# A change to a kernel

A Trainium2 kernel in raw Bass. Each change is traced through the code before it is run; then its result is given, and at the end why.

## The inputs

From the reference program:

~~~python
kernel_name = 'mk_conv_preact_d1_conv_nchw128_108dbe'
_drawn_inputs = setup_inputs
def setup_inputs(seed: int = 0):
    np.random.seed(seed)
    _w = jnp.asarray
    def _rec_inputs():
        import jax
        import jax.numpy as jnp
        _gk = jax.random.key(seed)
        x = -7.109e-05 + 0.9999 * jax.random.normal(jax.random.fold_in(_gk, 1), (8, 128, 256, 256), jnp.float32)
        return x
    x = _rec_inputs()
    def _L0_conv_setup():
        import jax, jax.numpy as jnp
        import numpy as np
        EPS = 1e-06
        key = jax.random.key(seed)
        kx, kw, kb = jax.random.split(key, 3)
        C = 128
        x = jax.random.normal(kx, (8, C, 256, 256), dtype=jnp.float32)
        W = jax.random.normal(kw, (C, C), dtype=jnp.float32) * (1.0 / np.sqrt(C))
        b = jax.random.normal(kb, (C,), dtype=jnp.float32) * 0.01
        return {'x': x, 'W': W, 'b': b}
    _L0_conv_all = _L0_conv_setup()
    _L0_conv_in = {k: v for k, v in _L0_conv_all.items() if k in ('W', 'b', )}
    del _L0_conv_all
    return {
        "x": x,
        "L0_conv_W": _L0_conv_in["W"],
        "L0_conv_b": _L0_conv_in["b"],
    }
def setup_inputs(seed=0):
    import zlib
    import numpy as np
    out = dict(_drawn_inputs(seed))
    spreads = {}
    factors = {'L0_conv_b': 8.0}
    for name, (base, spread) in spreads.items():
        noise = np.random.default_rng([zlib.crc32(name.encode()), seed]).standard_normal(out[name].shape)
        drawn = base * np.exp(spread * noise) if base else spread * noise
        out[name] = jnp.asarray(drawn.astype(out[name].dtype))
    for name, factor in factors.items():
        out[name] = (out[name] * factor).astype(out[name].dtype)
    return out
~~~

## The kernel

This version passes the check below.

~~~python
import numpy as np
import concourse.bass as bass
from concourse import mybir
from contextlib import ExitStack
F32 = mybir.dt.float32
BF16 = mybir.dt.bfloat16
ALU = mybir.AluOpType
ACT = mybir.ActivationFunctionType
AXIS_X = mybir.AxisListType.X
P = 128
GROUPS = 32
GN_EPS = 1e-5
NORM_EPS = 1e-6
TINY = 1e-30
SLOT = 1024
CHUNK = 128
TILES = 4
PARTS = SLOT // (TILES * CHUNK)
SPLIT = 4
ROWS = SPLIT * PARTS
BANK = 512
BUFFERS = 49
KEPT = 33
KEPT_FIRST = 8
KEPT_UNTIL = 42
PIVOT_STEP = 0
STATS_UNTIL = 58
STATS_DVE = 24
FIRST_DVE = 42
CHAIN_STEPS = 3
LAG_VAR = SPLIT
LAG_ROOT, LAG_FIT = LAG_VAR + 1, LAG_VAR + 2
LAG_SPREAD = LAG_VAR + CHAIN_STEPS
LAG_FACTOR = LAG_SPREAD + 1
LAG_OUT = LAG_SPREAD + 2
LAG_STORE = LAG_SPREAD + 3
NORM_LEAD = 1
LEAD = 3
STATS_LEAD = 2
STORE_STEPS = 1
DROP_STEPS = 2
LOAD_GAP = 0.62
CONST_COLS = {"group_avg": P, "sum_rows": ROWS * 32, "rows_bc": 1, "rows_c": 1, "norm_eps": 1}
def constants(channels):
    per = channels // GROUPS
    row = np.arange(P)
    piece = row % 32 // ROWS
    parts = {
        "group_avg": (row[:, None] // per == row[None] // per) / per,
        "sum_rows": np.tile(np.arange(32)[None] % ROWS == np.arange(ROWS)[:, None], (P, 1, 1)).reshape(P, -1),
        "rows_bc": ((piece == 1) | (piece == 2)).astype(np.float32)[:, None],
        "rows_c": (piece == 2).astype(np.float32)[:, None],
        "norm_eps": np.full((P, 1), NORM_EPS),
    }
    const = np.concatenate([parts[k].astype(np.float32) for k in CONST_COLS], axis=1)
    pick = np.zeros((P, ROWS, TILES), np.float32)
    for k in range(ROWS):
        for t in range(TILES):
            pick[(row // 32 == t) & (row % 32 % ROWS == k) & (piece < 3), k, t] = -0.5
    return const, pick.reshape(P, -1).astype(mybir.dt.np(BF16)), np.eye(P, dtype=np.float32)
def plan_statistics(slots, dve, until, free_phases):
    places = [t for t in range(until) if t % SPLIT in free_phases and t > PIVOT_STEP]
    begun = [(PIVOT_STEP, "dve", [PIVOT_STEP])]
    for d in range(dve - 1):
        step = places[d * len(places) // (dve - 1)]
        begun.append((step, "dve", [step]))
    passes = 2 * (slots - dve)
    at = [PIVOT_STEP + 1 + p * (until - PIVOT_STEP - 1) // passes for p in range(passes)]
    begun += [(at[p] + 0.5, "act", at[p:p + 2]) for p in range(0, passes, 2)]
    begun.sort()
    return Plan(begun)
class Places:
    def __init__(self, slots, kept, streamed, plan):
        self.slots = slots
        self.tenants = [[] for _ in range(BUFFERS)]
        drops = slots - len(kept)
        latest = {("stats", i): begin - STATS_LEAD for i, begin in enumerate(plan.begin)}
        latest.update({("stream", s): s - LEAD for s in streamed})
        begin = self.spaced(latest)
        span = {}
        for i in range(slots):
            if i < drops:
                span["stats", i] = begin["stats", i], plan.steps[i][-1] + DROP_STEPS
            else:
                span["stats", i] = begin["stats", i], slots + kept[i - drops] + LAG_STORE + STORE_STEPS
        for s in streamed:
            span["stream", s] = begin["stream", s], s + LAG_STORE + STORE_STEPS
        self.span = span
        self.buffer = {}
        for k in range(len(kept)):
            self.put(("stats", drops + k), k)
        for s in streamed:
            self.put(("stream", s), min(self.free("stream", s), key=lambda p: self.room(p, ("stream", s))[0]))
        for i in range(drops):
            self.put(("stats", i), max(self.free("stats", i), key=lambda p: min(self.room(p, ("stats", i)))))
        for p in range(BUFFERS):
            self.tenants[p].sort(key=lambda t: span[t][0] % slots)
    def spaced(self, latest):
        order = sorted(latest, key=lambda t: (latest[t], t))
        begin, after = dict(latest), latest[order[0]] + self.slots
        for _ in range(3):
            for tenant in reversed(order):
                begin[tenant] = after = min(latest[tenant], after - LOAD_GAP)
            after += self.slots
        return begin
    def put(self, tenant, p):
        self.buffer[tenant] = p
        self.tenants[p].append(tenant)
    def room(self, p, tenant):
        start, end = self.span[tenant]
        before, after = self.slots, self.slots
        for other in self.tenants[p]:
            o_start, o_end = self.span[other]
            gap = (o_start - start) % self.slots
            after = min(after, gap - (end - start))
            before = min(before, (self.slots - gap) % self.slots - (o_end - o_start))
        return before, after
    def free(self, kind, i):
        found = [p for p in range(BUFFERS) if min(self.room(p, (kind, i))) >= 0]
        assert found, (kind, i, self.span[kind, i])
        return found
    def turn(self, tenant, kind):
        same = sorted((t for t in self.tenants[self.buffer[tenant]] if t[0] == kind), key=lambda t: self.span[t][0])
        return same.index(tenant), len(same)
    def predecessors(self, tenant):
        mine = self.tenants[self.buffer[tenant]]
        at = mine.index(tenant)
        start = self.span[tenant][0]
        for k in range(1, len(mine) + 1):
            other = mine[at - k]
            o_start = self.span[other][0]
            yield other, -int((start - o_start) // self.slots) if other != tenant else 1
class Plan:
    def __init__(self, begun):
        self.engine = [engine for _, engine, _ in begun]
        self.begin = [steps[0] for _, _, steps in begun]
        self.steps = [steps for _, _, steps in begun]
        self.index = [self.engine[:i].count(e) for i, e in enumerate(self.engine)]
        self.bn_slots, self.act_slots = self.engine.count("dve"), self.engine.count("act")
    def at(self, step, engine):
        return [(i, p) for i, steps in enumerate(self.steps) if self.engine[i] == engine
                for p, t in enumerate(steps) if t == step]
def norm_gate_kernel(nc, x, w, bias, const, pick, ident, out):
    batches, _, pixels = x.shape
    slots = pixels // SLOT
    sets = slots // SPLIT
    others = KEPT - KEPT_FIRST
    kept_slots = list(range(KEPT_FIRST)) + [KEPT_FIRST + i * (KEPT_UNTIL - KEPT_FIRST) // others for i in range(others)]
    streamed_slots = [s for s in range(slots) if s not in kept_slots]
    drops = slots - KEPT
    assert slots * SLOT == pixels
    plan = plan_statistics(slots, STATS_DVE, STATS_UNTIL, range(3, SPLIT))
    first_plan = plan_statistics(slots, FIRST_DVE, STATS_UNTIL, range(SPLIT))
    assert len(plan.begin) == len(first_plan.begin) == slots
    places = Places(slots, kept_slots, streamed_slots, plan)
    def bn_before(n):
        return 0 if n == 0 else n * plan.bn_slots + (first_plan.bn_slots - plan.bn_slots)
    def act_before(n):
        if n == 0:
            return 0
        return n * (2 * plan.act_slots) + 2 * (first_plan.act_slots - plan.act_slots)
    with ExitStack() as ctx:
        def sb(name, shape, dt=F32):
            return ctx.enter_context(nc.sbuf_tensor(name, shape, dt))
        def ps(name, shape):
            return ctx.enter_context(nc.psum_tensor(name, shape, F32))
        def sem(name):
            return ctx.enter_context(nc.semaphore(name))
        tiles = sb("tiles", [P, BUFFERS, SLOT])
        squares = sb("squares", [P, 2, SLOT])
        scaled = sb("scaled", [P, 2, SLOT])
        unused = sb("unused", [P, 2, SLOT], mybir.dt.uint8)
        const_sb = sb("const_sb", [P, sum(CONST_COLS.values())])
        pick_sb = sb("pick_sb", [P, ROWS * TILES], BF16)
        w_t = sb("w_t", [P, P])
        bias_sb = sb("bias_sb", [P, 1])
        w_sum = sb("w_sum", [P, 1])
        bn = sb("bn", [P, 2 * plan.bn_slots, 6])
        act_sums = sb("act_sums", [P, 2, max(plan.act_slots, first_plan.act_slots)])
        gn = sb("gn", [P, 16])
        new_scalars = sb("new_scalars", [P, 4])
        norm_scalars = sb("norm_scalars", [P, 2])
        gate_shift = sb("gate_shift", [P, 1])
        out_shift = sb("out_shift", [P, 1])
        sum_sq = sb("sum_sq", [P, CHUNK])
        var = sb("var", [P, CHUNK])
        root = sb("root", [P, CHUNK])
        approx = sb("approx", [P, CHUNK])
        miss = sb("miss", [P, CHUNK])
        piece = sb("piece", [P, CHUNK], BF16)
        pieces = sb("pieces", [P, 2, CHUNK], BF16)
        factor = sum_sq
        sums_ps = ps("sums_ps", [P, 2, BANK // CHUNK, CHUNK])
        small_ps = sums_ps[:, 0, 0, 0:P]
        factor_ps = ps("factor_ps", [P, SLOT])
        proj_ps = ps("proj_ps", [P, 2, SLOT])
        at, col = {}, 0
        for name, n in CONST_COLS.items():
            at[name] = const_sb[:, col:col + n]
            col += n
        w_in = scaled[:, 0, 0:P]
        w_centred = scaled[:, 0, P:2 * P]
        ident_sb = scaled[:, 0, 2 * P:3 * P]
        bn_first = scaled[:, 1, 0:2 * first_plan.bn_slots * 6].rearrange("p (a b) -> p a b", b=6)
        neg_mean, inv_std, mean, gate_new = (new_scalars[:, i:i + 1] for i in range(4))
        consts_loaded = sem("consts_loaded")
        stats_loaded = [sem(f"stats_loaded{p}") for p in range(BUFFERS)]
        stream_loaded = {p: sem(f"stream_loaded{p}") for p in sorted({places.buffer["stream", s] for s in streamed_slots})}
        stored = [sem(f"stored{p}") for p in range(BUFFERS)]
        w_sum_ready = sem("w_sum_ready")
        w_centred_ready = sem("w_centred_ready")
        w_turned = sem("w_turned")
        w_ready = sem("w_ready")
        bn_done = sem("bn_done")
        act_done = sem("act_done")
        gn_step = sem("gn_step")
        group_mean_done = sem("group_mean_done")
        group_var_done = sem("group_var_done")
        gn_root_done = sem("gn_root_done")
        norm_scalars_set = sem("norm_scalars_set")
        gate_shift_set = sem("gate_shift_set")
        out_shift_set = sem("out_shift_set")
        normed = sem("normed")
        squared = sem("squared")
        summed = sem("summed")
        factors_spread = sem("factors_spread")
        scaled_done = sem("scaled_done")
        projected = sem("projected")
        gated = sem("gated")
        finished = sem("finished")
        sum_sq_done = sem("sum_sq_done")
        var_sum_done = sem("var_sum_done")
        var_done = sem("var_done")
        root_done = sem("root_done")
        root_sq_done = sem("root_sq_done")
        root_eps_done = sem("root_eps_done")
        approx_done = sem("approx_done")
        miss_done = sem("miss_done")
        miss_scaled = sem("miss_scaled")
        miss_squared = sem("miss_squared")
        factor_done = sem("factor_done")
        piece_a_done = sem("piece_a_done")
        rest_done = sem("rest_done")
        piece_b_done = sem("piece_b_done")
        pieces_done = sem("pieces_done")
        SUM_SQ_AFTER = 1
        GN_STEPS = 19
        GN_STEP = slots - 5
        def held_by(s):
            return places.buffer[("stats", drops + kept_slots.index(s)) if s in kept_slots else ("stream", s)]
        def place(s):
            return tiles[:, held_by(s), :]
        stores = [[s for s in range(slots) if held_by(s) == p] for p in range(BUFFERS)]
        def steps(own, before, nxt):
            return range(slots if own or nxt else LAG_STORE)
        def behind(step, lag, own, before, nxt=False):
            s = step - lag
            return s % slots if (before if s < 0 else own if s < slots else nxt) else None
        def set_behind(step, lag, b, own, before):
            if (step - lag) % SPLIT or behind(step, lag, own, before) is None:
                return None
            return b * sets + (step - lag) // SPLIT + 1
        def sums_of(s):
            return sums_ps[:, s // SPLIT % 2, 0:2, :]
        def wait_stats_data(eng, n, i):
            p = places.buffer["stats", i]
            turn, uses = places.turn(("stats", i), "stats")
            eng.wait_ge(stats_loaded[p], (n * uses + turn + 1) * 16)
            return tiles[:, p, :]
        def bn_of(of):
            return bn_first if of is first_plan else bn
        def pivot_of(of):
            return bn_of(of)[:, 0, 1:2]
        def over_periods(period, looks_ahead=False):
            for b in range(-1, batches + 1):
                ahead = {"more": b + 2 < batches} if looks_ahead else {}
                period(b, own=0 <= b < batches, before=b > 0, nxt=b + 1 < batches, **ahead)
        def columns(s):
            return slice(s * SLOT, (s + 1) * SLOT)
        def at_batch(array, b, s):
            return array[b, :, columns(s)]
        block = ctx.enter_context(nc.Block())
        @block.sync
        def _(sp):
            sp.dma_start(const_sb[:, :], const).then_inc(consts_loaded, 16)
            sp.dma_start(pick_sb[:, :], pick).then_inc(consts_loaded, 16)
            sp.dma_start(w_in, w).then_inc(consts_loaded, 16)
            sp.dma_start(ident_sb, ident).then_inc(consts_loaded, 16)
            sp.dma_start(bias_sb[:, :], bias).then_inc(consts_loaded, 16)
            def wait_item_done(n, i):
                of = first_plan if n == 0 else plan
                if of.engine[i] == "dve":
                    sp.wait_ge(bn_done, bn_before(n) + (of.index[i] + 1))
                else:
                    sp.wait_ge(act_done, act_before(n) + 2 * (of.index[i] + 1))
            def wait_buffer_free(tenant, b):
                for (kind, i), back in places.predecessors(tenant):
                    if 0 <= b - back + (kind == "stats") < batches:
                        break
                else:
                    return
                if kind == "stats" and i < drops:
                    wait_item_done(b - back + 1, i)
                else:
                    p = places.buffer[kind, i]
                    s = i if kind == "stream" else kept_slots[i - drops]
                    n = b - back if kind == "stream" else b - back + 1
                    sp.wait_ge(stored[p], (n * len(stores[p]) + stores[p].index(s) + 1) * 16)
            def load(tenant, b):
                kind, i = tenant
                p = places.buffer[tenant]
                wait_buffer_free(tenant, b)
                if kind == "stream":
                    sp.dma_start(tiles[:, p, :], at_batch(x, b, i)).then_inc(stream_loaded[p], 16)
                else:
                    s = streamed_slots[i] if i < drops else kept_slots[i - drops]
                    sp.dma_start(tiles[:, p, :], at_batch(x, b + 1, s)).then_inc(stats_loaded[p], 16)
            order = sorted(places.span, key=lambda t: (places.span[t][0], t))
            def period(b, own, before, nxt, more):
                for tenant in order:
                    start = places.span[tenant][0]
                    if (nxt if tenant[0] == "stats" else own) and (start >= 0 or not own):
                        load(tenant, b)
                for tenant in order:
                    start = places.span[tenant][0]
                    if start < 0 and (more if tenant[0] == "stats" else nxt):
                        load(tenant, b + 1)
            over_periods(period, looks_ahead=True)
            for p in range(BUFFERS):
                sp.wait_ge(stored[p], batches * len(stores[p]) * 16)
        @block.gpsimd
        def _(pool):
            def norm(b, step, s, own):
                batch = b if step + NORM_LEAD < slots else b + 1
                if s == 0:
                    pool.wait_ge(gn_step, (batch + 1) * GN_STEPS)
                    if own:
                        pool.wait_ge(normed, batch * slots)
                    nc.gpsimd.tensor_copy(norm_scalars[:, :], new_scalars[:, 0:2]).then_inc(norm_scalars_set, 1)
                    pool.wait_ge(norm_scalars_set, batch + 1)
                if s in streamed_slots:
                    turn, uses = places.turn(("stream", s), "stream")
                    pool.wait_ge(stream_loaded[held_by(s)], (batch * uses + turn + 1) * 16)
                nc.gpsimd.tensor_scalar(place(s), place(s), norm_scalars[:, 0:1], norm_scalars[:, 1:2],
                                        ALU.add, ALU.mult).then_inc(normed, 1)
            def finish(b, step, s, before):
                if s == 0:
                    if before:
                        pool.wait_ge(finished, b * slots)
                    nc.gpsimd.tensor_copy(out_shift[:, :], mean).then_inc(out_shift_set, 1)
                    pool.wait_ge(out_shift_set, b + 1)
                pool.wait_ge(gated, b * slots + step - LAG_OUT + 1)
                nc.gpsimd.tensor_scalar(place(s), place(s), 1.0, out_shift[:, 0:1],
                                        ALU.mult, ALU.add).then_inc(finished, 1)
            def correct(done):
                pool.wait_ge(approx_done, done)
                pool.wait_ge(miss_done, done)
                nc.gpsimd.tensor_tensor(miss[:, :], miss[:, :], approx[:, :], ALU.mult).then_inc(miss_scaled, 1)
                pool.wait_ge(miss_scaled, done)
                nc.gpsimd.tensor_tensor(miss[:, :], miss[:, :], approx[:, :], ALU.mult).then_inc(miss_squared, 1)
            def split_first(done):
                pool.wait_ge(piece_a_done, done)
                nc.gpsimd.tensor_tensor(factor[:, :], factor[:, :], piece[:, :], ALU.subtract).then_inc(rest_done, 1)
            def split_second(done, step):
                pool.wait_ge(piece_b_done, done)
                nc.gpsimd.tensor_tensor(pieces[:, (step - LAG_FIT) // SPLIT % 2, :], factor[:, :], piece[:, :],
                                        ALU.subtract).then_inc(pieces_done, 1)
            def period(b, own, before, nxt):
                for step in steps(own, before, nxt):
                    root_of = set_behind(step, LAG_ROOT, b, own, before)
                    fit_of = set_behind(step, LAG_FIT, b, own, before)
                    if (s := behind(step, -NORM_LEAD, own, before, nxt)) is not None:
                        norm(b, step, s, own)
                    if fit_of is not None:
                        split_first(fit_of)
                    if root_of is not None:
                        pool.wait_ge(root_sq_done, root_of)
                        nc.gpsimd.tensor_tensor(miss[:, :], var[:, :], miss[:, :], ALU.subtract).then_inc(miss_done, 1)
                        correct(root_of)
                    if (s := behind(step, LAG_OUT, own, before)) is not None:
                        finish(b, step, s, before)
                    if fit_of is not None:
                        split_second(fit_of, step)
            over_periods(period)
        @block.scalar
        def _(act):
            act.wait_ge(consts_loaded, 80)
            def statistics(n, step, of, count):
                for i, which in todo[:count]:
                    data = wait_stats_data(act, n, i)
                    a = of.index[i]
                    if a == 0 and which == 0:
                        act.wait_ge(bn_done, bn_before(n) + 1)
                    done = 2 * a + which
                    if n > 0 or done >= 2:
                        act.wait_ge(act_done, act_before(n) + (done - 1))
                    nc.scalar.activation(unused[:, which, :], data, (ACT.Identity, ACT.Square)[which], bias=pivot_of(of),
                                         scale=-1.0, accum_out=act_sums[:, which, a:a + 1]).then_inc(act_done, 1)
                del todo[:count]
            todo = []
            def period(b, own, before, nxt):
                of = plan if own else first_plan
                for step in steps(own, before, nxt):
                    if nxt:
                        todo.extend(of.at(step, "act"))
                    if own:
                        act.wait_ge(normed, b * slots + step + 1)
                        if before or step >= 2:
                            act.wait_ge(summed, b * slots + step - 1)
                        nc.scalar.activation(squares[:, step % 2, :], place(step), ACT.Square).then_inc(squared, 1)
                    if (done := set_behind(step, LAG_ROOT, b, own, before)) is not None:
                        act.wait_ge(var_done, done)
                        nc.scalar.activation(root[:, :], var[:, :], ACT.Sqrt).then_inc(root_done, 1)
                        act.wait_ge(root_done, done)
                        nc.scalar.add(approx[:, :], root[:, :], at["norm_eps"]).then_inc(root_eps_done, 1)
                        nc.scalar.activation(miss[:, :], root[:, :], ACT.Square).then_inc(root_sq_done, 1)
                    if (done := set_behind(step, LAG_FIT, b, own, before)) is not None:
                        act.wait_ge(factor_done, done)
                        nc.scalar.activation(piece[:, :], factor[:, :], ACT.Identity, scale=at["rows_bc"]).then_inc(piece_a_done, 1)
                        statistics(b + 1, step, of, 1)
                        act.wait_ge(rest_done, done)
                        nc.scalar.activation(piece[:, :], factor[:, :], ACT.Identity, scale=at["rows_c"]).then_inc(piece_b_done, 1)
                    if (done := set_behind(step, LAG_VAR, b, own, before)) is not None:
                        statistics(b + 1, step, of, SUM_SQ_AFTER)
                        act.wait_ge(summed, b * slots + step)
                        nc.scalar.activation(sum_sq[:, :], sums_of(step - LAG_VAR)[:, 0, :], ACT.Square).then_inc(sum_sq_done, 1)
                    statistics(b + 1, step, of, len(todo))
                    if nxt and step == GN_STEP + 3:
                        act.wait_ge(gn_step, (b + 1) * GN_STEPS + 12)
                        nc.scalar.activation(gn[:, 9:10], gn[:, 8:9], ACT.Sqrt).then_inc(gn_root_done, 1)
                    if (s := behind(step, LAG_STORE, own, before)) is not None:
                        act.wait_ge(finished, b * slots + step - LAG_STORE + 1)
                        b_of = b if step >= LAG_STORE else b - 1
                        act.dma_start(at_batch(out, b_of, s), place(s)).then_inc(stored[held_by(s)], 16)
            over_periods(period)
        @block.vector
        def _(dve):
            dve.wait_ge(consts_loaded, 80)
            nc.vector.reduce_sum(w_sum[:, :], w_in, AXIS_X).then_inc(w_sum_ready, 1)
            dve.wait_ge(w_sum_ready, 1)
            nc.vector.tensor_scalar(w_sum[:, :], w_sum[:, :], 1.0 / P, None, ALU.mult).then_inc(w_sum_ready, 1)
            dve.wait_ge(w_sum_ready, 2)
            nc.vector.tensor_scalar(w_centred, w_in, w_sum[:, 0:1], None, ALU.subtract).then_inc(w_centred_ready, 1)
            dve.wait_ge(w_turned, 1)
            nc.vector.tensor_copy(w_t[:, :], small_ps[:, 0:P]).then_inc(w_ready, 1)
            def gn_scalars(n, part, of):
                done = [(0, 9, 11, 12)[part]]
                def then(instruction):
                    done[0] += 1
                    instruction.then_inc(gn_step, 1)
                    dve.wait_ge(gn_step, n * GN_STEPS + done[0])
                def cell(i, m=1):
                    return gn[:, i:i + m]
                if part == 0:
                    total = slots * SLOT
                    bn_part = of.bn_slots / slots
                    dve.wait_ge(bn_done, bn_before(n) + of.bn_slots)
                    then(nc.vector.bn_aggr(cell(0, 2), bn_of(of)[:, 0:2 * of.bn_slots, :].rearrange("p a b -> p (a b)")))
                    dve.wait_ge(act_done, act_before(n) + 2 * of.act_slots)
                    then(nc.vector.reduce_sum(cell(2, 2), act_sums[:, :, 0:of.act_slots], AXIS_X))
                    then(nc.vector.tensor_scalar(cell(2, 2), cell(2, 2), 1.0 / total, None, ALU.mult))
                    then(nc.vector.tensor_scalar(cell(4), cell(0), pivot_of(of), None, ALU.subtract))
                    then(nc.vector.scalar_tensor_tensor(out=cell(5), in0=cell(4), scalar=cell(4), in1=cell(1),
                                                        op0=ALU.mult, op1=ALU.add))
                    then(nc.vector.scalar_tensor_tensor(out=cell(4), in0=cell(4), scalar=bn_part, in1=cell(2),
                                                        op0=ALU.mult, op1=ALU.subtract))
                    then(nc.vector.scalar_tensor_tensor(out=cell(5), in0=cell(5), scalar=bn_part, in1=cell(3),
                                                        op0=ALU.mult, op1=ALU.add))
                    then(nc.vector.scalar_tensor_tensor(out=cell(5), in0=cell(4), scalar=cell(4), in1=cell(5),
                                                        op0=ALU.mult, op1=ALU.subtract))
                    then(nc.vector.tensor_scalar(cell(6), cell(4), pivot_of(of), None, ALU.add))
                elif part == 1:
                    dve.wait_ge(group_mean_done, n + 1)
                    then(nc.vector.tensor_scalar(cell(7), cell(6), small_ps[:, 0:1], None, ALU.subtract))
                    then(nc.vector.scalar_tensor_tensor(out=cell(7), in0=cell(7), scalar=cell(7), in1=cell(5),
                                                        op0=ALU.mult, op1=ALU.subtract))
                elif part == 2:
                    dve.wait_ge(group_var_done, n + 1)
                    then(nc.vector.tensor_scalar(cell(8), small_ps[:, 1:2], 0.0, GN_EPS, ALU.max, ALU.add))
                else:
                    dve.wait_ge(gn_root_done, n + 1)
                    then(nc.vector.reciprocal(cell(10), cell(9)))
                    then(nc.vector.scalar_tensor_tensor(out=cell(11), in0=cell(8), scalar=cell(10), in1=cell(9),
                                                        op0=ALU.mult, op1=ALU.add))
                    then(nc.vector.tensor_scalar(cell(11), cell(11), 0.5, None, ALU.mult))
                    if n > 0:
                        dve.wait_ge(out_shift_set, n)
                    then(nc.vector.tensor_scalar(neg_mean, small_ps[:, 0:1], -1.0, None, ALU.mult))
                    then(nc.vector.tensor_copy(mean, small_ps[:, 0:1]))
                    then(nc.vector.tensor_scalar(gate_new, cell(11), bias_sb[:, 0:1], None, ALU.add))
                    then(nc.vector.reciprocal(inv_std, cell(11)))
                    assert done[0] == GN_STEPS
            def period(b, own, before, nxt):
                of = plan if own else first_plan
                for step in steps(own, before, nxt):
                    def scale():
                        if (s := behind(step, LAG_FACTOR, own, before)) is None:
                            return
                        count = b * slots + step - LAG_FACTOR
                        dve.wait_ge(factors_spread, count + 1)
                        if before or s >= 2:
                            dve.wait_ge(projected, count - 1)
                        nc.vector.tensor_tensor(scaled[:, s % 2, :], place(s), factor_ps[:, :], ALU.mult)\
                            .then_inc(scaled_done, 1)
                    def gate():
                        if (s := behind(step, LAG_OUT, own, before)) is None:
                            return
                        if s == 0:
                            if before:
                                dve.wait_ge(gated, b * slots)
                            nc.vector.tensor_copy(gate_shift[:, :], gate_new).then_inc(gate_shift_set, 1)
                            dve.wait_ge(gate_shift_set, b + 1)
                        dve.wait_ge(projected, b * slots + step - LAG_OUT + 1)
                        nc.vector.scalar_tensor_tensor(out=place(s), in0=proj_ps[:, s % 2, :], scalar=gate_shift[:, 0:1],
                                                       in1=place(s), op0=ALU.add, op1=ALU.mult).then_inc(gated, 1)
                    def var_of_sums(ready):
                        dve.wait_ge(sum_sq_done, ready)
                        nc.vector.scalar_tensor_tensor(out=var[:, :], in0=sum_sq[:, :], scalar=-1.0 / P,
                                                       in1=sums_of(step - LAG_VAR)[:, 1, :], op0=ALU.mult, op1=ALU.add)\
                            .then_inc(var_sum_done, 1)
                        dve.wait_ge(var_sum_done, ready)
                        nc.vector.tensor_scalar(var[:, :], var[:, :], TINY, 1.0 / (P - 1), ALU.max, ALU.mult)\
                            .then_inc(var_done, 1)
                    scale()
                    if nxt and step == GN_STEP + 3:
                        gn_scalars(b + 1, 2, of)
                    if (ready := set_behind(step, LAG_ROOT, b, own, before)) is not None:
                        dve.wait_ge(root_eps_done, ready)
                        nc.vector.reciprocal(approx[:, :], approx[:, :]).then_inc(approx_done, 1)
                    if (ready := set_behind(step, LAG_FIT, b, own, before)) is not None:
                        dve.wait_ge(miss_squared, ready)
                        nc.vector.scalar_tensor_tensor(out=factor[:, :], in0=miss[:, :], scalar=-2.0, in1=approx[:, :],
                                                       op0=ALU.add, op1=ALU.mult).then_inc(factor_done, 1)
                    gate()
                    if (ready := set_behind(step, LAG_VAR, b, own, before)) is not None:
                        var_of_sums(ready)
                    if nxt:
                        for i, _ in of.at(step, "dve"):
                            data = wait_stats_data(dve, b + 1, i)
                            j = 2 * of.index[i]
                            nc.vector.bn_stats(bn_of(of)[:, j, :], data[:, 0:BANK])
                            nc.vector.bn_stats(bn_of(of)[:, j + 1, :], data[:, BANK:SLOT]).then_inc(bn_done, 1)
                    if nxt and step == GN_STEP:
                        gn_scalars(b + 1, 0, of)
                    if nxt and step == GN_STEP + 2:
                        gn_scalars(b + 1, 1, of)
                    if nxt and step == GN_STEP + 3:
                        gn_scalars(b + 1, 3, of)
            over_periods(period)
        @block.tensor
        def _(pe):
            pe.wait_ge(consts_loaded, 80)
            pe.wait_ge(w_centred_ready, 1)
            nc.tensor.matmul(small_ps[:, 0:P], w_centred, ident_sb, start=True, stop=True).then_inc(w_turned, 1)
            pe.wait_ge(w_ready, 1)
            def chunk(h, t):
                first = (h * TILES + t) * CHUNK
                return slice(first, first + CHUNK)
            def spread(b, step, s):
                if s % SPLIT == 0:
                    pe.wait_ge(pieces_done, b * sets + (step - LAG_SPREAD) // SPLIT + 1)
                if step != LAG_SPREAD or b > 0:
                    pe.wait_ge(scaled_done, b * slots + step - LAG_SPREAD)
                for h in range(PARTS):
                    for t in range(TILES):
                        j = (s % SPLIT * PARTS + h) * TILES + t
                        mm = nc.tensor.matmul(factor_ps[:, chunk(h, t)], pick_sb[:, j:j + 1].to_broadcast([P, P]),
                                              pieces[:, s // SPLIT % 2, :], start=True, stop=True)
                mm.then_inc(factors_spread, 1)
            def sums(b, s, before):
                pe.wait_ge(squared, b * slots + s + 1)
                if s % SPLIT == 0 and (before or s >= 2 * SPLIT):
                    pe.wait_ge(var_sum_done, b * sets + s // SPLIT - 1)
                for which, data in enumerate((place(s), squares[:, s % 2, :])):
                    for h in range(PARTS):
                        k = s % SPLIT * PARTS + h
                        rows = at["sum_rows"][:, 32 * k:32 * k + 32]
                        for t in range(TILES):
                            mm = nc.tensor.matmul(sums_of(s)[32 * t:32 * t + 32, which, :], rows, data[:, chunk(h, t)],
                                                  start=(which == 0 and k == 0), stop=(which == 1 and k == ROWS - 1),
                                                  skip_group_check=True)
                mm.then_inc(summed, 1)
            def project(b, step, s):
                count = b * slots + step - LAG_FACTOR
                pe.wait_ge(scaled_done, count + 1)
                if step >= LAG_FACTOR + 2 or b > 0:
                    pe.wait_ge(gated, count - 1)
                for h in range(0, SLOT, BANK):
                    for q in range(0, P, 32):
                        mm = nc.tensor.matmul(proj_ps[q:q + 32, s % 2, h:h + BANK], w_t[:, q:q + 32],
                                              scaled[:, s % 2, h:h + BANK], start=True, stop=True)
                mm.then_inc(projected, 1)
            def period(b, own, before, nxt):
                for step in steps(own, before, nxt):
                    if nxt and step == GN_STEP + 2:
                        pe.wait_ge(gn_step, (b + 1) * GN_STEPS + 9)
                        if own:
                            pe.wait_ge(var_sum_done, b * sets + (sets - 1))
                        nc.tensor.matmul(small_ps[:, 0:1], at["group_avg"], gn[:, 6:7], start=True, stop=True)\
                            .then_inc(group_mean_done, 1)
                    if nxt and step == GN_STEP + 3:
                        pe.wait_ge(gn_step, (b + 1) * GN_STEPS + 11)
                        nc.tensor.matmul(small_ps[:, 1:2], at["group_avg"], gn[:, 7:8], start=True, stop=True)\
                            .then_inc(group_var_done, 1)
                    if (s := behind(step, LAG_SPREAD, own, before)) is not None:
                        spread(b, step, s)
                    if (s := behind(step, LAG_FACTOR, own, before)) is not None:
                        project(b, step, s)
                    if own:
                        sums(b, step, before)
            over_periods(period)
def kernel(x, L0_conv_W, L0_conv_b):
    import concourse.bacc as bacc
    from concourse.bass_utils import run_bass_kernel_spmd
    batches, channels, height, width = x.shape
    const, pick, ident = constants(channels)
    arrays = {
        "x": np.ascontiguousarray(x).reshape(batches, channels, height * width),
        "w": np.ascontiguousarray(L0_conv_W),
        "bias": np.ascontiguousarray(L0_conv_b).reshape(channels, 1),
        "const": const,
        "pick": pick,
        "ident": ident,
    }
    nc = bacc.Bacc("TRN2", target_bir_lowering=False, num_devices=1, dynamic_dma_scratch_size=1024)
    args = [nc.dram_tensor(k, a.shape, mybir.dt.from_np(a.dtype), kind="ExternalInput").ap() for k, a in arrays.items()]
    out = nc.dram_tensor("out", arrays["x"].shape, F32, kind="ExternalOutput").ap()
    norm_gate_kernel(nc, *args, out)
    result = run_bass_kernel_spmd(nc, [arrays], core_ids=[0])
    return result.results[0]["out"].reshape(x.shape)
~~~

## The check

Each version is built for the chip and then run in the instruction-level simulator with its race detector on. The run must end, and the outputs must be finite and agree with the reference within bounds. A version can fail by a data race, a semaphore race, a deadlock, NaN or inf, wrong values, a read of memory that it has not written, or a refusal by the build. The simulator fills memory that was never written with NaN and refuses most reads of bytes that still belong to an earlier tile.

## Change 1, to the kernel above

~~~diff
--- before.py
+++ after.py
@@ -262,6 +262,8 @@
             return b * sets + (step - lag) // SPLIT + 1
         def sums_of(s):
             return sums_ps[:, s // SPLIT % 2, 0:2, :]
+        def var_ps(s):
+            return sums_ps[:, s // SPLIT % 2, 2, :]
         def wait_stats_data(eng, n, i):
             p = places.buffer["stats", i]
             turn, uses = places.turn(("stats", i), "stats")
@@ -460,28 +462,22 @@
                     then(nc.vector.reduce_sum(cell(2, 2), act_sums[:, :, 0:of.act_slots], AXIS_X))
                     then(nc.vector.tensor_scalar(cell(2, 2), cell(2, 2), 1.0 / total, None, ALU.mult))
                     then(nc.vector.tensor_scalar(cell(4), cell(0), pivot_of(of), None, ALU.subtract))
-                    then(nc.vector.scalar_tensor_tensor(out=cell(5), in0=cell(4), scalar=cell(4), in1=cell(1),
-                                                        op0=ALU.mult, op1=ALU.add))
-                    then(nc.vector.scalar_tensor_tensor(out=cell(4), in0=cell(4), scalar=bn_part, in1=cell(2),
-                                                        op0=ALU.mult, op1=ALU.subtract))
-                    then(nc.vector.scalar_tensor_tensor(out=cell(5), in0=cell(5), scalar=bn_part, in1=cell(3),
-                                                        op0=ALU.mult, op1=ALU.add))
-                    then(nc.vector.scalar_tensor_tensor(out=cell(5), in0=cell(4), scalar=cell(4), in1=cell(5),
-                                                        op0=ALU.mult, op1=ALU.subtract))
+                    then(nc.vector.tensor_scalar(cell(5), cell(4), cell(4), cell(1), ALU.mult, ALU.add))
+                    then(nc.vector.tensor_scalar(cell(4), cell(4), bn_part, cell(2), ALU.mult, ALU.subtract))
+                    then(nc.vector.tensor_scalar(cell(5), cell(5), bn_part, cell(3), ALU.mult, ALU.add))
+                    then(nc.vector.tensor_scalar(cell(5), cell(4), cell(4), cell(5), ALU.mult, ALU.subtract))
                     then(nc.vector.tensor_scalar(cell(6), cell(4), pivot_of(of), None, ALU.add))
                 elif part == 1:
                     dve.wait_ge(group_mean_done, n + 1)
                     then(nc.vector.tensor_scalar(cell(7), cell(6), small_ps[:, 0:1], None, ALU.subtract))
-                    then(nc.vector.scalar_tensor_tensor(out=cell(7), in0=cell(7), scalar=cell(7), in1=cell(5),
-                                                        op0=ALU.mult, op1=ALU.subtract))
+                    then(nc.vector.tensor_scalar(cell(7), cell(7), cell(7), cell(5), ALU.mult, ALU.subtract))
                 elif part == 2:
                     dve.wait_ge(group_var_done, n + 1)
                     then(nc.vector.tensor_scalar(cell(8), small_ps[:, 1:2], 0.0, GN_EPS, ALU.max, ALU.add))
                 else:
                     dve.wait_ge(gn_root_done, n + 1)
                     then(nc.vector.reciprocal(cell(10), cell(9)))
-                    then(nc.vector.scalar_tensor_tensor(out=cell(11), in0=cell(8), scalar=cell(10), in1=cell(9),
-                                                        op0=ALU.mult, op1=ALU.add))
+                    then(nc.vector.tensor_scalar(cell(11), cell(8), cell(10), cell(9), ALU.mult, ALU.add))
                     then(nc.vector.tensor_scalar(cell(11), cell(11), 0.5, None, ALU.mult))
                     if n > 0:
                         dve.wait_ge(out_shift_set, n)
@@ -515,11 +511,11 @@
                                                        in1=place(s), op0=ALU.add, op1=ALU.mult).then_inc(gated, 1)
                     def var_of_sums(ready):
                         dve.wait_ge(sum_sq_done, ready)
-                        nc.vector.scalar_tensor_tensor(out=var[:, :], in0=sum_sq[:, :], scalar=-1.0 / P,
+                        nc.vector.scalar_tensor_tensor(out=var_ps(step - LAG_VAR), in0=sum_sq[:, :], scalar=-1.0 / P,
                                                        in1=sums_of(step - LAG_VAR)[:, 1, :], op0=ALU.mult, op1=ALU.add)\
                             .then_inc(var_sum_done, 1)
                         dve.wait_ge(var_sum_done, ready)
-                        nc.vector.tensor_scalar(var[:, :], var[:, :], TINY, 1.0 / (P - 1), ALU.max, ALU.mult)\
+                        nc.vector.tensor_scalar(var[:, :], var_ps(step - LAG_VAR), TINY, 1.0 / (P - 1), ALU.max, ALU.mult)\
                             .then_inc(var_done, 1)
                     scale()
                     if nxt and step == GN_STEP + 3:
~~~

### Trace

1. The hunks, in diff order:
 - New `var_ps(s)` returns `sums_ps[:, s // SPLIT % 2, 2, :]`, which is fp32 columns 256..383 of the same bank as `sums_of(s)`.
 - `gn_scalars` part 0: four `scalar_tensor_tensor` become `tensor_scalar` with column operands, over gn cells 1 to 5.
 - Part 1: one such rewrite on cells 7 and 5. Part 3: one on cells 8 to 11.
 - `var_of_sums`: the first instruction's output moves from SBUF `var` to PSUM `var_ps`, and the second reads `var_ps` and writes `var`. Semaphores `var_sum_done` and `var_done` are unchanged.

2. Geometry of `var_ps`. `sums_ps` is [128, 2, 4, 128] fp32. One index of axis 1 is 4*128*4 = 2048 bytes, one bank. `sums_of` uses chunks 0 and 1 and `var_ps` uses chunk 2, so the tensor does not grow. `small_ps = sums_ps[:, 0, 0, 0:P]` is chunk 0 of bank 0. The new bytes overlap no older bytes, but they do share banks.

3. Do the rewritten scalar formulas keep their values? `scalar_tensor_tensor` gives (in0 op0 scalar) op1 in1. `tensor_scalar(cell(4), cell(4), bn_part, cell(2), mult, subtract)` gives cell4*bn_part - cell2, the same. `cell(5) = cell4*cell4 - cell5` and `cell7*cell7 - cell5` also match, and so does `cell8*cell10 + cell9`. All pointer scalars are fp32, and the Trainium skill's Vector engine page requires two pointer scalars to share a dtype, which holds.

4. Are the pointer scalars fresh? That page warns that a [P,1] value used as a scalar by the next instruction can be read stale without a semaphore. `then` increments `gn_step` and waits `n * GN_STEPS + done[0]` after every instruction, so each cell has landed. The count of calls is still 9 + 2 + 1 + 7 = 19. This closes on `dve.wait_ge(gn_step, n * GN_STEPS + done[0])`.

5. Are the new operands legal? The first variance instruction has in0 `sum_sq` in SBUF, in1 in PSUM, and a 4-byte PSUM output. Only one tensor input is in PSUM. The second has one PSUM input and an SBUF output. VectorE may read and write fp32 in PSUM. It writes `var_ps` in full before the read, and `dve.wait_ge(var_sum_done, ready)` stands between. No unwritten read occurs.

6. Does `var` still have its readers protected? Set k is written at step 4k+4. ACT and Pool read it for set k at step 4k+5, and `dve.wait_ge(miss_squared, ready)` at step 4k+6 follows those reads. The next write comes at 4k+8. Closed.

7. Ordinary reuse of a bank: `sums` for set k+2 waits `var_sum_done` >= b*16 + k + 1, which says only that the first variance instruction of set k has ended. The second one now reads that same bank. Can the PE write there during that read? Set k+2 begins at step 4k+8. At step 4k+7 PE runs `spread` with s = 4k and `pe.wait_ge(pieces_done, ...)` for set k. `pieces_done` follows `piece_b_done`, `rest_done`, `piece_a_done`, `factor_done`, `miss_squared`, `root_sq_done`, and finally `act.wait_ge(var_done, done)`. So the second instruction has completed.
 - First trip: set 0 has its variance at step 4 and spread at 7; set 2 starts at 8.
 - Middle: set 7 has its variance at 32 and spread at 35; set 9 starts at 36.
 - End: set 14 has its variance at 60 and spread at 63; the next batch's set 0 starts at step 0. Set 15 has its variance at the next batch's step 0 and spread at step 3; bank 1 is rewritten at step 4.
 All closed by the `pieces_done` wait.

8. Other PE writes to these banks are the group-norm matmuls into `small_ps`, bank 0. `GN_STEP = slots - 5` = 59. At step 61 PE runs:
 `pe.wait_ge(gn_step, (b + 1) * GN_STEPS + 9)`
 `if own: pe.wait_ge(var_sum_done, b * sets + (sets - 1))`
 `nc.tensor.matmul(small_ps[:, 0:1], ...)`.
 With sets = 16 the second wait is for 15 in batch 0, met by set 14. Set 14 lies in bank 14 % 2 = 0, the bank of `small_ps`.

9. Is set 14's second instruction ordered before that matmul? At DVE step 60, `var_of_sums(15)` issues the first instruction, which raises `var_sum_done` to 15. DVE then passes its own wait for 15 and reads `var_ps(56)` in bank 0, all 128 partitions. The same increment releases the PE matmul, which writes bank 0 on all four quadrants. Before the change that second instruction touched only SBUF `var`, so the wait on `var_sum_done` was enough.

10. Could another wait order the two?
 - `gn_step` at +9 is reached by part 0 at DVE step 59, before the step-60 variance.
 - PE step 60 `spread` waits for `scaled_done` 53, and `project` (s = 52) waits for 53; both come from `scale()`, first in DVE step 60, ahead of the variance. `gated` 51 comes from DVE step 59.
 - PE step 60 `sums` waits for `squared` 61, which ACT raises at the start of its step 60, before `sum_sq` for set 14. Its `var_sum_done` wait is for 14.
 - The step-61 matmul precedes that step's `spread`, and `pieces_done` for set 14 is waited for only at step 63.
 No chain reaches `var_done` of set 14. Nothing in the other direction holds DVE back either: its next wait on the PE's mean is `group_mean_done`, in step 61.

11. Do disjoint columns excuse it? The matmul writes column 0 and DVE reads columns 256..383. The PSUM page of the Trainium skill states that two engines on the same bank and quadrant at once collide even at disjoint columns, and that accesses must be guarded by bank and quadrant. So the pair is an unordered bank conflict, though not a byte overlap. Actual overlap depends on whether PE has finished the step-60 `project` and `sums` by then; the ordering is absent on every schedule.

12. The remaining places: the second matmul at step 62 waits `gn_step` +11, from DVE step 61, after set 14's second instruction in DVE's strict FIFO and with waits between. Period b = -1 has no variance work and periods 7 and 8 have no `nxt`, so the pair arises in batches 0 to 6. The initial `w_turned` matmul is long past. ACT reads the bank only before `sum_sq_done`, so ACT and DVE do not meet there.

13. Weighing: the algebra, operand rules and ordinary bank reuse hold. The sole fault found is the step-61 mean matmul against the read of `var_ps` for set 14 in bank 0, first met in batch 0. No value is overwritten and no wait becomes circular. The forecast is a data race in the form of a PSUM bank conflict; the residual doubt is that the bytes are disjoint and the PE may arrive late.

Verdict before the run: it fails with a data race (chance of passing: 24 in 100).

### Result

The version failed with a data race.

~~~text
PsumBankConflict: PSUM bank conflict (core 0): PE WRITE(sums_ps) and the earlier DVE READ(sums_ps) both use PSUM bank 0, partitions 0-31, and nothing orders them: the earlier instruction is DVE instruction #328 and engine PE is only synchronized with DVE instructions through #327.
Prior Instruction I-11277 : DVE TensorScalarPtr wait:S[var_sum_done]>=15 out=[dt.float32@var_set:[[128, 128], [1, 128]]] in=[dt.float32@sums_ps_set+256:[[1024, 128], [1, 128]], 0.000000000000000000000000000001, 0.007874015748031496] op0=AluOpType.max reverse0=False op1=AluOpType.mult reverse1=False apply_transpose=False is_tensor_scalar_addr=False is_scalar_tensor_tensor=False is_tensor_tensor_scan=False negate_second_output=False  update:S[var_done]++1
Current Instruction I-17314 :  PE Matmult wait:S[var_sum_done]>=15 out=[dt.float32@sums_ps_set:[[1024, 128], [1, 1]]] in=[dt.float32@gn_set+6:[[16, 128], [1, 1]], dt.float32@const_sb_set:[[387, 128], [1, 128]]] start_tensor_calc=True stop_tensor_calc=True tile_size=(128, 128) tile_position=(0, 0)  update:S[group_mean_done]++1
~~~

## Trying a fix

Steps 8 to 11 found this fault. DVE #328, I-11277, reads bank 0 before `var_done` rises; PE I-17314 waits only `var_sum_done` >= 15, which covers DVE through #327. The mean matmul must wait for `var_done` instead. Step 7's `pieces_done` already covers `sums`.

~~~diff
--- before.py
+++ after.py
@@ -592,5 +592,5 @@
                         pe.wait_ge(gn_step, (b + 1) * GN_STEPS + 9)
                         if own:
-                            pe.wait_ge(var_sum_done, b * sets + (sets - 1))
+                            pe.wait_ge(var_done, b * sets + (sets - 1))
                         nc.tensor.matmul(small_ps[:, 0:1], at["group_avg"], gn[:, 6:7], start=True, stop=True)\
                             .then_inc(group_mean_done, 1)
~~~

`var_done` rises once per set, so 15 in batch 0 means set 14's read of `var_ps` has ended; later batches add 16 each. DVE raises it in step 60, before waiting for `group_mean_done` in step 61, so no circle forms. Set 15's increment follows the counted ones on DVE. The remaining risk is a fault hidden later in the batch, such as the rewritten parts 1 and 3, but their values trace correctly. Chance of passing: 92 in 100.

The patched version passed the check.

The run confirms that ordering the mean matmul behind `var_done` cures the fault, with every line of the change kept, though the patched version was not run on a chip. What is given up is the overlap of that matmul with set 14's read of `var_ps`, the conflict itself. `sums` still waits for `var_sum_done` and leans on `pieces_done`; a direct `var_done` wait there would not depend on that chain.

## Why change 1 failed

The deciding rule is in the Trainium skill's PSUM page: guard by bank and quadrant, disjoint columns included. In the original kernel the second variance instruction touched only SBUF `var`, so `var_sum_done` marked DVE's last use of the bank for set 14. By that page a chip would raise `PSUM_COLLISION` and could return wrong reads if the two overlap in time; no chip run shows whether they do.

The trace in hindsight. Steps 8 to 10 decided it, and they hold: set 14 falls in bank 0, the counted increment comes before the read of `var_ps`, and no other wait reaches that read. Recounted, `GN_STEP` is 59, and the 19 `gn_step` increments still add up as 9 + 2 + 1 + 7. Step 11's use of the bank rule matches the message, which objects although the columns differ. The result settles step 13's doubt about disjoint bytes for the checker; overlap in time on a chip stays open. The patched version left the wait in `sums` alone and passed, which agrees with step 7's chain through `pieces_done`. Step 12's second matmul is ordered by `gn_step` +11.

To carry over. When an intermediate moves from SBUF into a PSUM bank that another engine also uses, find the first and the last instruction that now touch the bank for it. Check that each access by another engine to the same bank and quadrant, read or write, is ordered ahead of the first or behind the completion of the last, directly or through a chain of waits as in step 7, whatever columns it touches.
